# A change to a kernel

A Trainium2 kernel in raw Bass. Each change is traced through the code before it is run; then its result is given, and at the end why.

## The inputs

From the reference program:

~~~python
kernel_name = 'mk_conv_attn_hybrid_d4_conv_nhwc128_2ca581'
~~~

The reference program's inputs, by name, type and shape:

~~~text
x: float32 [4, 48, 48, 128]
L0_conv_in_proj_w: float32 [512, 128]
L0_conv_conv_w: float32 [256, 1, 3, 3]
L0_conv_conv_b: float32 [256]
L0_conv_x_proj_w: float32 [4, 40, 256]
L0_conv_dt_proj_w: float32 [4, 256, 8]
L0_conv_dt_proj_b: float32 [4, 256]
L0_conv_A_logs: float32 [1024, 16]
L0_conv_Ds: float32 [1024]
L0_conv_norm_g: float32 [256]
L0_conv_norm_b: float32 [256]
L0_conv_out_proj_w: float32 [128, 256]
L1_conv_kernel: float32 [3, 3, 128, 128]
L1_conv_bias: float32 [128]
L1_conv_offset_w: float32 [3, 3, 128, 18]
L1_conv_offset_b: float32 [18]
L2_attn_Wq: float32 [128, 128]
L2_attn_bq: float32 [128]
L2_attn_Wk: float32 [128, 128]
L2_attn_bk: float32 [128]
L2_attn_Wv: float32 [128, 128]
L2_attn_bv: float32 [128]
L2_attn_Wo: float32 [128, 128]
L2_attn_bo: float32 [128]
L2_ffn_router_w: float32 [128, 8]
L2_ffn_router_b: float32 [8]
L2_ffn_expert_w: float32 [8, 128, 128]
L2_ffn_expert_b: float32 [8, 128]
L3_attn_Wq: float32 [128, 128]
L3_attn_Wk: float32 [128, 128]
L3_attn_Wv: float32 [128, 128]
L3_ffn_sigma: float32 [16]
L3_ffn_phi: float32 [4096, 16]
L3_ffn_M_u: float32 [4, 3, 128, 128]
L3_ffn_M_phi_plus: float32 [4, 16, 128, 128]
L3_ffn_M_phi_minus: float32 [4, 16, 128, 128]
L3_ffn_log_weights: float32 [4]
L3_ffn_gumbel: float32 [4]
~~~

## The kernel

This version passes the check below. Parts that the changes do not touch are left out, as marked.

~~~python
from contextlib import ExitStack
import numpy as np
import concourse.bass as bass
from concourse import mybir
F32 = mybir.dt.float32
BF16 = mybir.dt.bfloat16
F16 = mybir.dt.float16
I32 = mybir.dt.int32
U32 = mybir.dt.uint32
ALU = mybir.AluOpType
ACT = mybir.ActivationFunctionType
AX = mybir.AxisListType
ds = bass.ds
P = 128
NB, HH, WW, C = 4, 48, 48, 128
L = HH * WW
NT = NB * L
BANK = 512
class Steps:
    def __init__(self, eng, sem, base=0):
        self.eng, self.sem, self.base, self.n = eng, sem, base, 0
    def mark(self, ins):
        ins.then_inc(self.sem, 1)
        self.n += 1
    def wait(self):
        self.eng.wait_ge(self.sem, self.base + self.n)
    def link(self, ins):
        self.mark(ins)
        self.wait()
class Semaphores:
    def __init__(self, nc, ctx, prefix):
        self.nc, self.ctx, self.prefix, self.made = nc, ctx, prefix, []
    def __call__(self, name):
        self.made.append(self.ctx.enter_context(self.nc.semaphore(self.prefix + name)))
        return self.made[-1]
    def clear(self):
        with self.nc.Block() as block:
            @block.gpsimd
            def _(pool):
                for s in self.made:
                    pool.sem_clear(s)
DI, NS, RK, KD = 256, 16, 8, 4
RC = 384
NRC = L // RC
PW = WW + 2
NTE = 5
LB = RC // P
NCH = KD * NRC
NSTEP = NCH * NS
# ... lines 50 to 56 stand in the diff
            return ctx.enter_context(nc.sbuf_tensor("l0_" + name, shape, dt))
        sem = Semaphores(nc, ctx, "l0_")
        ps = w["psum"]
        in_w = sb("in_w", [P, 2 * DI])
        conv_w = sb("conv_w", [P, 2, 9])
        conv_b = sb("conv_b", [P, 2])
        xp_w = sb("xp_w", [P, KD, 2, RK + 2 * NS])
        dtp_w = sb("dtp_w", [64, KD, DI])
        A = sb("A", [P, KD, 2, NS])
        Dk = sb("Dk", [P, KD, 2])
        Dsum = sb("Dsum", [P, 2])
        ng = sb("ng", [P, 2])
        nb = sb("nb", [P, 2])
        out_w = sb("out_w", [P, 2, C])
        ident = sb("ident", [P, P])
        gmat = sb("gmat", [P, P])
        ones_d = sb("ones_d", [P, P])
        diag = sb("diag", [P, 2, NTE, P])
        gnx = sb("gnx", [P, L])
        stats = sb("stats", [P, NRC, 6])
        mv = sb("mv", [P, 2])
        m2 = sb("m2", [P, 2])
        gst = sb("gst", [P, 4])
        xc = sb("xc", [P, 2, L])
        yT = sb("yT", [P, 2, L // P, DI])
        arena = sb("arena", [P, 29688 + 6 * RC])
        def cut(at, n):
            return arena[:, at:at + n]
        xpad = cut(0, 2 * PW * PW).rearrange("p (h y x) -> p h y x", h=2, y=PW)
        sig = cut(2 * PW * PW, 2 * RC).rearrange("p (r l) -> p r l", r=2)
        hbuf = cut(0, NS * RX).rearrange("p (n l) -> p n l", n=NS)
        dtv, dtu = (cut(12384 + 1536 * i, 4 * RC).rearrange("p (r h l) -> p r h l", r=2, h=2) for i in range(2))
        dtuT = cut(15456, 4 * RC).rearrange("p (r t d) -> p r t d", r=2, t=LB)
        soft = cut(16992, 2 * RC).rearrange("p (h l) -> p h l", h=2)
        xT = cut(29688, 6 * RC).rearrange("p (r t d) -> p r t d", r=3, t=LB)
        diagB = cut(19296, 3 * RC).rearrange("p (r t l) -> p r t l", r=3, t=LB)
        decay = cut(20448, NDC * RX).rearrange("p (r l) -> p r l", r=NDC)
        hC = cut(23544, NHC * 2 * RC).rearrange("p (r h l) -> p r h l", r=NHC, h=2)
        Cs = cut(26616, NCS * RC).rearrange("p (r l) -> p r l", r=NCS)
        low = cut(28920, 2 * RC).rearrange("p (r l) -> p r l", r=2)
        BT = sb("BT", [P, 2, LB, NS])
        gate = cut(0, 2 * L).rearrange("p (h l) -> p h l", h=2)
        sq = cut(4608, 4 * RC).rearrange("p (r h l) -> p r h l", r=2, h=2)
        rs = cut(6144, 2 * RC).rearrange("p (r l) -> p r l", r=2)
        xres = cut(6912, L)
        yacc = cut(9216, 2 * L).rearrange("p (h l) -> p h l", h=2)
        s_x, s_a, s_v, s_gm, s_px = (sem(n) for n in ("x_loaded", "act_step", "dve_step", "gn_mean", "xin_made"))
        s_cv, s_cs, s_tap, s_mz = (sem(n) for n in ("conv_made", "conv_summed", "tap_added", "pad_zeroed"))
        scan_sem = Semaphores(nc, ctx, "l0s_")
        s_id, s_rows, s_lo, s_dtp, s_btp, s_bt, s_sf, s_dt, s_du, s_tp, s_tc = (scan_sem(n) for n in (
            "ident_laid", "rows_made", "rows_copied", "dt_projected", "B_turned", "B_copied", "softplus_step", "dt_made",
            "dtu_made", "dtu_turned", "dtu_copied"))
        s_xT, s_dg, s_x2, s_exp, s_scan, s_hc, s_y, s_ye = (scan_sem(n) for n in (
            "input_turned", "B_diagonal", "input_made", "decay_made", "scanned", "hC_made", "y_summed", "y_kept"))
        s_nil, s_cr = scan_sem("nil_columns"), scan_sem("carried")
        s_cw = [scan_sem(f"C_rows_stored_{r}") for r in range(2)]
        s_cl = [scan_sem(f"C_laid_{r}") for r in range(NCS)]
        s_xr, s_st, s_z, s_sg, s_gt, s_mn, s_ce, s_sq, s_vr, s_ln, s_rs, s_sc, s_gy, s_o, s_res = (sem(n) for n in (
            "x_again", "stored", "gate_proj", "gate_sigmoid", "gate_made", "mean", "centred", "squared", "var",
            "log_var", "rstd", "scaled", "gated", "out_made", "residual"))
        s_p1, s_tn, s_td = sem("pe1"), sem("sum_turned"), sem("sum_added")
        s_gs, s_ra = sem("gn_step"), sem("gn_rstd")
        NGS = NRC + 6
        group_ps = ps[:, 6 * BANK:6 * BANK + 2]
        def gn_part(dve, j, i, st):
            if i == 0:
                dve.wait_ge(s_x, 16 * j + 16)
            st.mark(dve.bn_stats(stats[:, i, :], gnx[:, i * RC:(i + 1) * RC]))
        def gn_moments(dve, j, st):
            st.wait()
            dve.tensor_copy(m2[:, 0:1], stats[:, 0, 0:1])
            st.link(dve.bn_aggr(mv[:], stats[:]))
            st.link(dve.tensor_tensor(m2[:, 1:2], mv[:, 0:1], mv[:, 0:1], ALU.mult))
            st.link(dve.tensor_tensor(m2[:, 1:2], m2[:, 1:2], mv[:, 1:2], ALU.add))
            dve.tensor_copy(m2[:, 0:1], mv[:, 0:1]).then_inc(s_gm, 1)
        def gn_variance(dve, j, st):
            dve.wait_ge(s_p1, j + 1)
            st.link(dve.tensor_copy(gst[:, 0:2], group_ps))
            st.link(dve.tensor_tensor(gst[:, 2:3], gst[:, 0:1], gst[:, 0:1], ALU.mult))
            dve.tensor_tensor(gst[:, 3:4], gst[:, 1:2], gst[:, 2:3], ALU.subtract).then_inc(s_gm, 1)
# ... lines 137 to 150 left out
        with nc.Block() as block:
            loads = [(in_w[:], w["in_w"]), (conv_w[:], w["conv_w"]), (conv_b[:], w["conv_b"]), (xp_w[:], w["xp_w"]),
                     (dtp_w[32:33 + RK], w["dtp_w"]), (A[:], w["A_logs"]), (Dk[:], w["Ds"]),
# ... lines 154 to 188 left out
        for b in range(NB):
            with nc.Block() as block:
                NPB = 2 * NRC
                @block.vector
                def _(dve):
                    st = Steps(dve, s_v, b * NPB)
                    def rows(ap):
                        return ap.rearrange("p (y x) -> p y x", y=8)
# ... lines 197 to 201 left out
                    for n in range(NPB):
# ... lines 203 to 206 left out
                        for t in range(NTE, 9):
                            src = xpad[:, h, 8 * c + t // 3:8 * c + t // 3 + 8, t % 3:t % 3 + WW]
                            if t == NTE:
                                ins = dve.tensor_scalar(rows(xs), src, conv_w[:, h, t:t + 1], conv_b[:, h:h + 1], ALU.mult, ALU.add)
                            else:
                                ins = dve.scalar_tensor_tensor(rows(xs), src, conv_w[:, h, t:t + 1], rows(xs), ALU.mult, ALU.add)
                            ins.then_inc(s_tap, 1)
# ... lines 214 to 225 left out
                    act.preload_act_table_set("sigmoid_and_others")
                    act.wait_ge(s_mz, b + 1)
                    for n in range(NPB):
                        h, c = n // NRC, n % NRC
                        act.wait_ge(s_px, b * NPB + n + 1)
                        at.mark(act.activation(xpad[:, h, 1 + 8 * c:9 + 8 * c, 1:1 + WW],
                                               ps[:, BANK * (1 + n % 3):BANK * (1 + n % 3) + RC].rearrange("p (y x) -> p y x", y=8),
                                               ACT.Copy))
                    for n in range(NPB):
                        h, c = n // NRC, n % NRC
                        act.wait_ge(s_cs, b * NPB + n + 1)
                        if n >= 2:
                            act.wait_ge(s_v, b * NPB + n - 1)
                        at.mark(act.activation(sig[:, n % 2, :], xc[:, h, c * RC:(c + 1) * RC], ACT.Sigmoid))
                @block.gpsimd
                def _(pool):
                    pool.memset(xpad[:, :, 0:PW:PW - 1, :], 0.0)
                    pool.memset(xpad[:, :, 1:PW - 1, 0:PW:PW - 1], 0.0).then_inc(s_mz, 1)
                    pool.wait_ge(s_st, (b + 1) * NRC * 16)
                @block.tensor
                def _(pe):
                    pe.wait_ge(s_gs, b * NGS + NGS)
                    for n in range(NPB):
                        h, c = n // NRC, n % NRC
                        if n >= 3:
                            pe.wait_ge(s_a, b * 2 * NPB + n - 2)
                        pe.matmul(ps[:, BANK * (1 + n % 3):BANK * (1 + n % 3) + RC], in_w[:, h * P:(h + 1) * P],
                                  gnx[:, c * RC:(c + 1) * RC], start=True, stop=True).then_inc(s_px, 1)
                    pe.wait_ge(s_a, b * 2 * NPB + NPB)
                    for n in range(NPB):
                        h, c = n // NRC, n % NRC
                        if n >= 4:
                            pe.wait_ge(s_cs, b * NPB + n - 3)
                        for t in range(NTE):
                            mm = pe.matmul(ps[:, BANK * (4 + n % 4):BANK * (4 + n % 4) + RC], diag[:, h, t, :],
                                           xpad[:, h, 8 * c + t // 3:8 * c + t // 3 + 8, t % 3:t % 3 + WW],
                                           start=(t == 0), stop=(t == NTE - 1))
                        mm.then_inc(s_cv, 1)
            with nc.Block() as block:
                def chunk(g):
                    k, j = g // NRC, g % NRC
                    col = (NRC - 1 - j) * RC if k >= 2 else j * RC
                    return k, slice(col, col + RC)
                def inputs(g, h):
                    k, cs = chunk(g)
                    if k % 2 == 0:
                        return xc[:, h, cs]
                    return xc[:, h, :].rearrange("p (y x) -> p x y", y=HH)[:, cs.start // HH:cs.stop // HH, :]
                turned = [s for s in range(NSTEP) if s % NS in TURNED]
                straight = [s for s in range(NSTEP) if s % NS not in TURNED]
                rank = {s: i for own in (turned, straight) for i, s in enumerate(own)}
                ident_ps = ps[:, 6 * BANK:6 * BANK + P]
                work = 7 * BANK
                def delta_ps(g, h):
                    o = work if g else 2 * BANK * h
                    return ps[:, o:o + RC]
                def turned_dtu_ps(g):
                    return work if g else 4 * BANK
                x2_ps = [ps[:, 2 * BANK * r + X2_AT:2 * BANK * r + X2_AT + RX] for r in range(2)]
                def half(h):
                    return slice(2 + h * (RC + 2), 2 + h * (RC + 2) + RC)
                def halves(row):
                    return row[:, 2:2 * RC + 6].rearrange("p (h l) -> p h l", h=2)[:, :, 0:RC]
                y_ps = ps[:, 4 * BANK:4 * BANK + LB * DI].rearrange("p (t d) -> p t d", t=LB)
                @block.sync
                def _(sp):
                    def store_C(g):
                        sp.wait_ge(s_lo, g + 1)
                        if g >= 2:
                            sp.wait_ge(s_hc, NS * (g - 1))
                        sp.dma_start(c_rows[g % 2], low[NS:2 * NS, g % 2, :]).then_inc(s_cw[g % 2], 16)
                    store_C(0)
                    for s in range(NSTEP):
                        g = s // NS
                        if s % NS == 8 and g + 1 < NCH:
                            store_C(g + 1)
                        if s % NS == 0:
                            sp.wait_ge(s_cw[g % 2], 16 * (g // 2 + 1))
                        if s >= NCS:
                            sp.wait_ge(s_hc, s - NCS + 1)
# ... lines 306 to 321 stand in the diff
                        mm.then_inc(s_btp, 1)
                    def delta(g, h):
                        if h and g:
                            pe.wait_ge(s_dt, 2 * g + 1)
                        else:
                            pe.wait_ge(s_lo, g + 1)
                        pe.matmul(delta_ps(g, h), dtp_w[32:33 + RK, g // NRC, h * P:(h + 1) * P], low[32:33 + RK, g % 2, :],
                                  start=True, stop=True).then_inc(s_dtp, 1)
                    def turn_dtu(g, part):
                        if part and g:
# ... lines 332 to 338 stand in the diff
                                mm = pe.transpose(ps[:, o:o + P], dtu[:, g % 2, h, t * P:(t + 1) * P], ident[:])
                        mm.then_inc(s_tp, 1)
                    def make_input(s):
                        n, g = s % NS, s // NS
                        if n == 0:
                            pe.wait_ge(s_tc, 2 * g + 2)
                        if n in TURNED:
                            pe.wait_ge(s_xT, rank[s] + 1)
                        else:
                            pe.wait_ge(s_dg, rank[s] + 1)
                        if s >= 2:
                            pe.wait_ge(s_scan, s - 1)
                        for h in range(2):
                            for t in range(LB):
                                o = 2 * BANK * (s % 2) + X2_AT + half(h).start + t * P
                                if n in TURNED:
                                    mm = pe.transpose(ps[:, o:o + P], xT[:, rank[s] % 3, t, h * P:(h + 1) * P], ident[:])
                                else:
                                    mm = pe.matmul(ps[:, o:o + P], dtuT[:, g % 2, t, h * P:(h + 1) * P], diagB[:, rank[s] % 3, t, :],
                                                   start=True, stop=True)
                        mm.then_inc(s_x2, 1)
                    def sum_states(s):
                        n, g = s % NS, s // NS
                        pe.wait_ge(s_hc, s + 1)
                        if n == 0 and g:
                            pe.wait_ge(s_ye, g)
                        for t in range(LB):
                            for h in range(2):
                                mm = pe.matmul(y_ps[:, t, h * P:(h + 1) * P], hC[:, s % NHC, h, t * P:(t + 1) * P], ident[:],
                                               start=(n == 0 and h == 0 and t % 2 == 0), stop=(n == NS - 1), is_transpose=True,
# ... lines 369 to 382 stand in the diff
                            turn_dtu(g, 1)
                    pe.transpose(ident_ps, ident[:], ident[:]).then_inc(s_id, 1)
                    for slot in range(NS):
# ... lines 386 to 394 stand in the diff
                    for s in range(NSTEP - 3, NSTEP):
                        sum_states(s)
                @block.scalar
                def _(act):
                    act.preload_act_table_set("natural_log_exp_and_others")
                    def copy_rows(g):
                        act.wait_ge(s_rows, g + 1)
                        if g >= 2:
                            act.wait_ge(s_cw[g % 2], 16 * (g // 2))
                        act.activation(low[0:RK + 2 * NS, g % 2, :], ps[0:RK + 2 * NS, work:work + RC], ACT.Copy).then_inc(s_lo, 1)
                    def copy_B(g):
                        act.wait_ge(s_btp, g + 1)
                        act.activation(BT[:, g % 2].rearrange("p t n -> p (t n)"), ps[:, work + RC:work + RC + LB * NS],
                                       ACT.Copy).then_inc(s_bt, 1)
                    def softplus(g, h):
                        n = 2 * g + h
                        act.wait_ge(s_dtp, n + 1)
                        act.activation(soft[:, h, :], delta_ps(g, h), ACT.Abs).then_inc(s_sf, 1)
                        act.wait_ge(s_sf, 3 * n + 1)
                        act.activation(soft[:, h, :], soft[:, h, :], ACT.Exp, scale=-1.0).then_inc(s_sf, 1)
                        act.wait_ge(s_sf, 3 * n + 2)
                        act.activation(soft[:, h, :], soft[:, h, :], ACT.Ln, bias=1.0).then_inc(s_sf, 1)
                    def copy_dtu(g, part):
                        act.wait_ge(s_tp, 2 * g + part + 1)
                        t, m = ((0, 2), (2, 1))[part]
                        o = turned_dtu_ps(g) + (0 if g else t * DI)
                        act.activation(dtuT[:, g % 2, t:t + m, :].rearrange("p t d -> p (t d)"), ps[:, o:o + m * DI],
                                       ACT.Copy).then_inc(s_tc, 1)
                    def turned_input(s):
                        n, g, i = s % NS, s // NS, rank[s]
                        act.wait_ge(s_bt, g + 1)
                        act.wait_ge(s_tc, 2 * g + 2)
                        if i >= 3:
                            act.wait_ge(s_x2, turned[i - 3] + 1)
                        for t in range(LB):
                            ins = act.activation(xT[:, i % 3, t, :], dtuT[:, g % 2, t, :], ACT.Copy, scale=BT[:, g % 2, t, n:n + 1])
                        ins.then_inc(s_xT, 1)
                    def decays(s):
                        n, g = s % NS, s // NS
                        if n == 0:
                            act.wait_ge(s_dt, 2 * g + 2)
                        if s >= NDC:
                            act.wait_ge(s_scan, s - NDC + 1)
                        for h in range(2):
                            act.activation(decay[:, s % NDC, half(h)], dtv[:, g % 2, h, :], ACT.Exp,
                                           scale=A[:, g // NRC, h, n:n + 1]).then_inc(s_exp, 1)
                    def keep_y(g):
                        act.wait_ge(s_y, NS * (g + 1))
# ... lines 443 to 456 stand in the diff
                            copy_dtu(g, 1)
                    copy_rows(0)
                    softplus(0, 0)
                    softplus(0, 1)
                    copy_B(0)
                    decays(0)
                    copy_dtu(0, 0)
                    copy_dtu(0, 1)
                    decays(1)
                    for s in range(4):
                        if s % NS in TURNED:
                            turned_input(s)
                    for s in range(NSTEP):
                        if s + 2 < NSTEP:
                            decays(s + 2)
                        g = s // NS - 1
                        if s % NS == 3 and 0 <= g < 2 * NRC:
                            keep_y(g)
                        if s // NS + 1 < NCH:
                            project(s // NS + 1, s % NS)
                        if s + 4 < NSTEP and (s + 4) % NS in TURNED:
                            turned_input(s + 4)
                @block.vector
                def _(dve):
                    def delta(g, h):
                        n = 2 * g + h
                        dve.wait_ge(s_sf, 3 * n + 3)
                        dve.scalar_tensor_tensor(dtv[:, g % 2, h, :], delta_ps(g, h), 0.0, soft[:, h, :], ALU.max, ALU.add).then_inc(s_dt, 1)
                    def diagonal(s):
                        n, g, i = s % NS, s // NS, rank[s]
                        dve.wait_ge(s_bt, g + 1)
                        if i >= 3:
                            dve.wait_ge(s_x2, straight[i - 3] + 1)
                        dve.tensor_tensor(diagB[:, i % 3], ident_ps.unsqueeze(1).broadcast_to([P, LB, P]),
                                          BT[:, g % 2, :, n:n + 1].broadcast_to([P, LB, P]), ALU.mult).then_inc(s_dg, 1)
                    def open_columns(s, turn):
                        back = turn == 1
                        for h in range(2):
                            o = half(h).stop if back else half(h).start - 2
                            dve.memset(x2_ps[s % 2][:, o:o + 1], 0.0 if back else 1.0)
                            ins = dve.memset(x2_ps[s % 2][:, o + 1:o + 2], 1.0 if back else 0.0)
                        ins.then_inc(s_nil, 1)
                        dve.wait_ge(s_nil, 2 * turn + s % 2 + 1)
                    def scan(s):
                        n, g = s % NS, s // NS
                        run = slice(2 * RC + 5, 1, -1) if g // NRC >= 2 else slice(0, 2 * RC + 4)
                        if s >= NS:
                            dve.wait_ge(s_hc, s - NS + 1)
                        dve.wait_ge(s_exp, 2 * s + 2)
                        dve.wait_ge(s_x2, s + 1)
                        dve.wait_ge(s_cr, s + 1)
                        if s % (NSTEP // 2) < 2:
                            open_columns(s, s // (NSTEP // 2))
                        dve.tensor_tensor_scan(hbuf[:, n, run], decay[:, s % NDC, run],
                                               x2_ps[s % 2][:, run], 0.0, ALU.mult, ALU.add).then_inc(s_scan, 1)
                    def add_y(g):
                        dve.wait_ge(s_y, NS * (g + 1))
                        k, cs = chunk(g)
# ... lines 515 to 523 stand in the diff
                        project(0, slot)
                    for s in range(2):
                        if s % NS not in TURNED:
                            diagonal(s)
                    for s in range(NSTEP):
                        if s + 2 < NSTEP and (s + 2) % NS not in TURNED:
                            diagonal(s + 2)
                        scan(s)
                        if s // NS + 1 < NCH:
                            project(s // NS + 1, s % NS)
                        g = s // NS - 1
                        if s % NS == 2 and g >= 2 * NRC:
                            add_y(g)
# ... lines 537 to 550 stand in the diff
                        n, g = s % NS, s // NS
                        back = g // NRC >= 2
                        zero_at, at = (half(0).stop + 1, half(0).stop) if back else (half(0).start - 2, half(0).start - 1)
                        end = half(0).start if back else half(0).stop - 1
                        if s % (NSTEP // 2) < NDC:
                            pool.memset(pair(decay[:, s % NDC, :], zero_at), 0.0)
                        if g % NRC == 0:
                            ins = pool.memset(pair(decay[:, s % NDC, :], at), 0.0)
# ... lines 559 to 565 stand in the diff
                        pool.wait_ge(s_scan, s + 1)
                        if s + 3 < NSTEP:
                            carry(s + 3)
                        pool.wait_ge(s_cl[s % NCS], 16 * (s // NCS + 1))
                        if s >= NHC:
# ... lines 571 to 578 stand in the diff
                def _(sp):
                    sp.dma_start(xres, x_in[:, ds(b * L, L)]).then_inc(s_xr, 16)
                    sp.wait_ge(s_z, (b + 1) * NRC)
                    sp.dma_start(gnx[:], w["x_next"][:, ds(b * L, L)]).then_inc(s_x, 16)
                    for c in range(NRC):
                        col = b * L + c * RC
                        sp.wait_ge(s_res, b * NRC + c + 1)
                        sp.dma_start(x_out[:, ds(col, RC)], xres[:, c * RC:(c + 1) * RC]).then_inc(s_st, 16)
                mean_ps = [ps[:, BANK * r:BANK * r + RC] for r in range(2)]
                var_ps = [ps[:, BANK * (2 + r):BANK * (2 + r) + RC] for r in range(2)]
                o_ps = [ps[:, BANK * (4 + r):BANK * (4 + r) + RC] for r in range(2)]
                z_ps = [ps[:, 2 * BANK * r:2 * BANK * (r + 1)].rearrange("p (h l) -> p h l", h=2)[:, :, 0:RC] for r in (2, 3)]
                pieces = [(o, h, c) for o in range(2) for h in range(2) for c in range(NRC)]
                NPC = len(pieces)
                t_ps = [ps[:, BANK * r:BANK * r + RC] for r in range(4)]
                i0 = b * NRC
                @block.vector
                def _(dve):
                    for c in range(NRC):
                        for i in range(c * NPC // NRC, (c + 1) * NPC // NRC):
                            o, h, m = pieces[i]
                            cs = slice(m * RC, (m + 1) * RC)
                            dve.wait_ge(s_tn, b * NPC + i + 1)
                            if o == 0:
                                dve.scalar_tensor_tensor(yacc[:, h, cs], xc[:, h, cs], Dsum[:, h:h + 1], t_ps[i % 4], ALU.mult, ALU.add).then_inc(s_td, 1)
                            else:
                                own = yacc[:, h, :].rearrange("p (y x) -> p x y", y=HH)[:, cs.start // HH:cs.stop // HH, :]
                                dve.wait_ge(s_td, b * NPC + (h + 1) * NRC)
                                dve.tensor_tensor(own, own, t_ps[i % 4].rearrange("p (x y) -> p x y", y=HH), ALU.add).then_inc(s_td, 1)
                        cs = slice(c * RC, (c + 1) * RC)
                        dve.wait_ge(s_sg, i0 + c + 1)
                        dve.tensor_tensor(gate[:, :, cs], gate[:, :, cs], z_ps[c % 2], ALU.mult).then_inc(s_gt, 1)
                    def scale(c):
                        cs = slice(c * RC, (c + 1) * RC)
                        dve.wait_ge(s_rs, i0 + c + 1)
                        for h in range(2):
                            dve.scalar_tensor_tensor(yacc[:, h, cs], yacc[:, h, cs], ng[:, h:h + 1], rs[:, c % 2, :], ALU.mult, ALU.mult).then_inc(s_sc, 1)
                        for h in range(2):
                            dve.wait_ge(s_sc, (i0 + c) * 2 + h + 1)
                            dve.scalar_tensor_tensor(yacc[:, h, cs], yacc[:, h, cs], nb[:, h:h + 1], gate[:, h, cs], ALU.add, ALU.mult).then_inc(s_gy, 1)
                    def residual(c):
                        cs = slice(c * RC, (c + 1) * RC)
                        if c == 0:
                            dve.wait_ge(s_xr, 16 * b + 16)
                        dve.wait_ge(s_o, i0 + c + 1)
                        dve.tensor_tensor(xres[:, cs], xres[:, cs], o_ps[c % 2], ALU.add).then_inc(s_res, 1)
                    st = Steps(dve, s_gs, (b + 1) * NGS)
                    for c in range(NRC + 3):
                        if c < NRC:
                            cs = slice(c * RC, (c + 1) * RC)
                            dve.wait_ge(s_mn, i0 + c + 1)
                            dve.tensor_tensor(yacc[:, :, cs], yacc[:, :, cs], mean_ps[c % 2].unsqueeze(1).broadcast_to([P, 2, RC]),
                                              ALU.subtract).then_inc(s_ce, 1)
                        if c < NRC:
                            gn_part(dve, b + 1, c, st)
                        if c == NRC:
                            gn_moments(dve, b + 1, st)
                        if c == NRC + 1:
                            gn_variance(dve, b + 1, st)
                        if 2 <= c <= NRC + 1:
                            scale(c - 2)
                        if c == NRC + 2:
                            gn_scale(dve, b + 1, st)
                        if c >= 3:
                            residual(c - 3)
                @block.scalar
                def _(act):
                    act.preload_act_table_set("sigmoid_and_others")
                    for c in range(NRC):
                        act.wait_ge(s_z, i0 + c + 1)
                        act.activation(gate[:, :, c * RC:(c + 1) * RC], z_ps[c % 2], ACT.Sigmoid).then_inc(s_sg, 1)
                    act.preload_act_table_set("natural_log_exp_and_others")
                    for c in range(NRC + 1):
                        if c < NRC:
                            act.wait_ge(s_ce, i0 + c + 1)
                            if c >= 2:
                                act.wait_ge(s_vr, i0 + c - 1)
                            act.activation(sq[:, c % 2], yacc[:, :, c * RC:(c + 1) * RC], ACT.Square).then_inc(s_sq, 1)
                        if c:
                            d = c - 1
# ... lines 659 to 729 left out
def layers12(nc, x_in, w, wa, wm, tables):
    with ExitStack() as ctx:
# ... lines 732 to 734 left out
        ps = w["psum"]
# ... lines 736 to 744 left out
        gpad = sb("gpad", [P, HH + 2, WW + 2])
# ... lines 746 to 810 left out
        with nc.Block() as block:
            @block.sync
            def _(sp):
# ... lines 814 to 825 left out
                for b in range(NB):
                    for q in range(4):
# ... lines 828 to 831 left out
                        for x, n in ((0, 2 - dx), (50 - dx, 1 + dx)):
                            sp.dma_start(grids[b][2 - dy:2 - dy + HH, x:x + n, q, :],
                                         zero[0:HH, 0:n * C].rearrange("p (x c) -> p x c", x=n)).then_inc(s_zd, 16)
# ... lines 835 to 844 left out
            def _(dve):
# ... lines 846 to 860 left out
                def scale(b):
# ... lines 862 to 866 left out
                    dve.tensor_copy(gpad[:, 1:1 + HH, 1:1 + WW], gx[:].rearrange("p (y x) -> p y x", y=HH)).then_inc(s_gx, 1)
                def add_offsets(b, m):
                    dve.wait_ge(s_po, b * NPR + m + 1)
                    dst = offs[:, m * PR * WW:(m + 1) * PR * WW].rearrange("p (y x) -> p y x", y=PR)
                    for t in range(3):
                        src = prep[32 * t:32 * t + 2 * TAPS, 0:PR * (WW + 2)].rearrange("p (y x) -> p y x", y=PR)[:, :, t:t + WW]
                        if t:
                            dve.wait_ge(s_oc, (b * NPR + m) * 2 + t)
                            ins = dve.tensor_tensor(dst, dst, src, ALU.add)
                        else:
                            ins = dve.tensor_scalar(dst, src, off_b[:, 0:1], None, ALU.add)
                        ins.then_inc(s_oc if t < 2 else s_ao, 1)
# ... lines 879 to 881 left out
                def corners(b):
                    dve.wait_ge(s_ao2, b + 1)
                    sx.link(dve.tensor_scalar(near[:], near[:], -2.0, float(HH), ALU.max, ALU.min))
# ... lines 885 to 896 left out
                def prepare(b, slot):
                    if slot == 0:
                        statistics(b)
                    elif slot == 1:
                        variance(b)
                    elif slot == 2:
                        scale(b)
                    elif 3 <= slot < 3 + NPR:
                        add_offsets(b, slot - 3)
                    elif slot == 11:
                        copy_offsets(b)
                    elif slot == 12:
                        corners(b)
                    elif slot == 13:
# ... lines 911 to 937 left out
                def add_state(j, c):
                    if c == 0:
                        return dve.tensor_copy(kvs[:], state_ps)
                    ins = dve.tensor_tensor(kvs[:], kvs[:], state_ps, ALU.add)
                    if c == NCW - 1:
                        sv.link(ins)
                        dve.tensor_tensor(kvm[:], kvs[:, 0:C], heads[:], ALU.mult)
                        ins = dve.tensor_scalar(ksm[:], heads[:], kvs[:, C:C + 1], None, ALU.mult)
                    return ins
# ... lines 947 to 985 left out
                def take(k):
# ... lines 987 to 1003 left out
                    if j is not None:
# ... lines 1005 to 1029 left out
                        elif 32 <= r < 34:
# ... lines 1031 to 1076 left out
            def _(pe):
                def early(b, slot, n):
# ... lines 1079 to 1083 left out
                    elif 3 <= slot < 3 + NPR:
# ... lines 1085 to 1093 left out
                    elif slot == 3 + NPR:
# ... lines 1095 to 1210 left out
            def _(act):
# ... lines 1212 to 1222 left out
                def prepare(b, slot):
                    if slot == 1:
                        rstd(b)
                    elif 3 <= slot < 3 + NPR:
# ... lines 1227 to 1285 left out
def normalize(nc, ctx, sem, name, ps, src, dst, ones_c, eps, n=NCK, width=BANK):
# ... lines 1287 to 1341 left out
        ps = w["psum"]
# ... lines 1343 to 1485 left out
        ps = w["psum"]
# ... lines 1487 to 1622 left out
def layer3_attention(nc, w):
    with ExitStack() as ctx:
# ... lines 1625 to 1627 left out
        ps = w["psum"]
# ... lines 1629 to 1635 left out
        S = sb("S", [P, 3, L])
# ... lines 1637 to 1689 left out
        with nc.Fori(0, NB) as b:
            with nc.Block() as block:
# ... lines 1692 to 1700 left out
                def _(pe):
                    pe.wait_ge(s_xb, b + 1)
                    for n in range(NPJ):
                        if 4 <= n < 4 + 2 * NRC:
                            pe.wait_ge(s_pl, b * 2 * NRC + n - 3)
                        elif n >= 4:
# ... lines 1707 to 1870 left out
def layer3_spectral(nc, w, f_scr, f_sum, out):
    with ExitStack() as ctx:
# ... lines 1873 to 1875 left out
        ps = w["psum"]
# ... lines 1877 to 2050 left out
        for b in range(NB):
# ... lines 2052 to 2060 left out
            with nc.Block() as block:
# ... lines 2062 to 2083 left out
                def _(pe):
                    for n in range(NXG):
# ... lines 2086 to 2088 left out
                        elif n < 2 * LB + 2:
# ... lines 2090 to 2092 left out
                        elif n == NXG - 1:
# ... lines 2094 to 2112 left out
            with nc.Block() as block:
# ... lines 2114 to 2240 left out
                def _(dve):
                    def mix_step(kk, i, r, step, total):
# ... lines 2243 to 2253 left out
                        for z in range(2):
                            own, weight = Wm[:, r, z, m], mweight[:, ds(kk, 1), z, m:m + 1]
                            if m == 0:
                                ins = dve.tensor_scalar(own, own, weight, None, ALU.mult)
                            else:
                                ins = dve.scalar_tensor_tensor(own, own, weight, Wm[:, r, z, m - 1], ALU.mult, ALU.add)
                            ins.then_inc(s_mm, 1)
# ... lines 2261 to 2449 left out
            nc.psum_tensor("psum", [P, 8 * BANK], F32) as psum:
# ... lines 2451 to 2471 left out
def kernel(**inputs):
# ... lines 2473 to 2475 left out
    arrays = lay_out(inputs)
    arrays["x"] = np.asarray(inputs["x"]).reshape(NT, C).T
# ... lines 2478 to 2490 left out
    return np.ascontiguousarray(got.T).reshape(NB, HH, WW, C)
~~~

## The check

Each version is built for the chip and then run in the instruction-level simulator with its race detector on. The run must end, and the outputs must be finite and agree with the reference within bounds. A version can fail by a data race, a semaphore race, a deadlock, NaN or inf, wrong values, a read of memory that it has not written, or a refusal by the build. The simulator fills memory that was never written with NaN and refuses most reads of bytes that still belong to an earlier tile. The race detector takes semaphore waits and drains, with what follows from them, as order. Queue order serves between TensorE's matmuls and transposes, except in the row-tile case below; on another engine it does not order a compute instruction's write after an earlier compute instruction's read, whatever the distance. It also counts as data races, when nothing orders them, two engines on one PSUM bank and 32-partition quadrant, reads included; two matmuls from different row tiles of one tiling mode into one bank and quadrant; and two Pool instructions in which different Q7 cores both read or both write the same 16 partitions, the cores being counted from each operand's start partition. A wait on an engine's compute instruction covers its earlier compute instructions. Most reads of SBUF or PSUM bytes last written under another tensor's name are refused, padding included.

## Change 1, to the kernel above

~~~diff
--- before.py
+++ after.py
@@ -50,7 +50,7 @@
 NCS, NDC, NHC = 6, 4, 4
 RX = 2 * RC + 6
 X2_AT = BANK - RC - 4
-TURNED = (1, 2, 3, 6, 8, 11, 13, 14)
+TURNED = (1, 2, 3, 6, 9, 12, 13, 14)
 def layer0(nc, x_in, w, x_out, c_rows):
     with ExitStack() as ctx:
         def sb(name, shape, dt=F32):
@@ -306,16 +306,14 @@
                         sp.dma_start(Cs[:, s % NCS, :], c_rows[g % 2, s % NS:s % NS + 1, :].broadcast_to([P, RC])).then_inc(s_cl[s % NCS], 16)
                 @block.tensor
                 def _(pe):
-                    def rows(g):
-                        if g:
+                    def rows(g, h):
+                        if h == 0 and g:
                             pe.wait_ge(s_tc, 2 * g)
-                        k = g // NRC
-                        for h in range(2):
-                            mm = pe.matmul(ps[0:RK + 2 * NS, work:work + RC], xp_w[:, k, h, :], inputs(g, h), start=(h == 0), stop=(h == 1))
-                        mm.then_inc(s_rows, 1)
+                        mm = pe.matmul(ps[0:RK + 2 * NS, work:work + RC], xp_w[:, g // NRC, h, :], inputs(g, h), start=(h == 0), stop=(h == 1))
+                        if h == 1:
+                            mm.then_inc(s_rows, 1)
                     def turn_B(g):
-                        if g:
-                            pe.wait_ge(s_dt, 2 * g + 2)
+                        pe.wait_ge(s_lo, g + 1)
                         for t in range(LB):
                             o = work + RC + t * NS
                             mm = pe.transpose(ps[:, o:o + NS], low[0:NS, g % 2, t * P:(t + 1) * P], ident[0:NS, 0:NS])
@@ -332,7 +330,7 @@
                             pe.wait_ge(s_tc, 2 * g + 1)
                         else:
                             pe.wait_ge(s_bt, g + 1)
-                            pe.wait_ge(s_du, g + 1)
+                            pe.wait_ge(s_du, 2 * g + 2)
                         for t in ((0, 1), (2,))[part]:
                             for h in range(2):
                                 o = turned_dtu_ps(g) + (t % 2 if g else t) * DI + h * P
@@ -369,14 +367,14 @@
                                                skip_group_check=True)
                         mm.then_inc(s_y, 1)
                     def project(g, slot):
-                        if slot == 0:
-                            rows(g)
-                        elif slot == 2:
+                        if slot < 2:
+                            rows(g, slot)
+                        elif slot == 3:
                             delta(g, 0)
-                        elif slot == 5:
+                        elif slot == 4:
+                            turn_B(g)
+                        elif slot == 6:
                             delta(g, 1)
-                        elif slot == 8:
-                            turn_B(g)
                         elif slot == 10:
                             turn_dtu(g, 0)
                         elif slot == 12:
@@ -386,9 +384,11 @@
                         project(0, slot)
                     make_input(0)
                     for s in range(NSTEP):
+                        if s % NS == 2 and s >= 3:
+                            sum_states(s - 3)
                         if s + 1 < NSTEP:
                             make_input(s + 1)
-                        if s >= 3:
+                        if s % NS != 2 and s >= 3:
                             sum_states(s - 3)
                         if s // NS + 1 < NCH:
                             project(s // NS + 1, s % NS)
@@ -443,14 +443,14 @@
                         k, cs = chunk(g)
                         act.activation(yT[:, k, cs.start // P:cs.stop // P, :], y_ps, ACT.Copy).then_inc(s_ye, 1)
                     def project(g, slot):
-                        if slot == 1:
+                        if slot == 2:
                             copy_rows(g)
-                        elif slot == 3:
+                        elif slot == 4:
                             softplus(g, 0)
-                        elif slot == 6:
+                        elif slot == 5:
+                            copy_B(g)
+                        elif slot == 7:
                             softplus(g, 1)
-                        elif slot == 9:
-                            copy_B(g)
                         elif slot == 11:
                             copy_dtu(g, 0)
                         elif slot == 13:
@@ -515,9 +515,9 @@
                         own = yT[:, k - 2, cs.start // P:cs.stop // P, :]
                         dve.tensor_tensor(own, own, y_ps, ALU.add).then_inc(s_ye, 1)
                     def project(g, slot):
-                        if slot == 4:
+                        if slot == 5:
                             delta(g, 0)
-                        elif slot == 7:
+                        elif slot == 8:
                             delta(g, 1)
                     dve.wait_ge(s_id, 1)
                     for slot in range(NS):
@@ -537,14 +537,12 @@
                     add_y(NCH - 1)
                 @block.gpsimd
                 def _(pool):
-                    def delta_u(g):
-                        for h in range(2):
-                            pool.wait_ge(s_dt, 2 * g + h + 1)
-                            out, src = dtu[:, g % 2, h, :], dtv[:, g % 2, h, :]
-                            if g // NRC % 2:
-                                out, src = (a.rearrange("p (x y) -> p x y", y=HH) for a in (out, src))
-                            ins = pool.tensor_tensor(out, src, inputs(g, h), ALU.mult)
-                        ins.then_inc(s_du, 1)
+                    def delta_u(g, h):
+                        pool.wait_ge(s_dt, 2 * g + h + 1)
+                        out, src = dtu[:, g % 2, h, :], dtv[:, g % 2, h, :]
+                        if g // NRC % 2:
+                            out, src = (a.rearrange("p (x y) -> p x y", y=HH) for a in (out, src))
+                        pool.tensor_tensor(out, src, inputs(g, h), ALU.mult).then_inc(s_du, 1)
                     def pair(row, o):
                         return row[:, o:o + RC + 3:RC + 2]
                     def carry(s):
@@ -559,7 +557,8 @@
                         else:
                             ins = pool.tensor_copy(pair(decay[:, s % NDC, :], at), pair(hbuf[:, n, :], end))
                         ins.then_inc(s_cr, 1)
-                    delta_u(0)
+                    for h in range(2):
+                        delta_u(0, h)
                     for s in range(3):
                         carry(s)
                     for s in range(NSTEP):
@@ -571,8 +570,8 @@
                             pool.wait_ge(s_y, s - NHC + 1)
                         pool.tensor_tensor(hC[:, s % NHC], halves(hbuf[:, s % NS, :]), Cs[:, s % NCS, :].unsqueeze(1).broadcast_to([P, 2, RC]),
                                            ALU.mult).then_inc(s_hc, 1)
-                        if s % NS == 7 and s // NS + 1 < NCH:
-                            delta_u(s // NS + 1)
+                        if s % NS in (5, 8) and s // NS + 1 < NCH:
+                            delta_u(s // NS + 1, s % NS // 8)
             scan_sem.clear()
             with nc.Block() as block:
                 @block.sync
~~~

### Trace

1. Hunks in order.
 - `TURNED`: slots 8, 11 become 9, 12. Touches `rank`, `xT`, `diagB`, `s_xT`, `s_dg`.
 - PE `rows(g, h)`: one matmul per call, bank 7 columns 0..383, `s_rows` on h=1. `turn_B` now waits only `s_lo`; bank 7 columns 384..431.
 - `turn_dtu`: waits `s_du >= 2g+2`.
 - PE `project`: rows at slots 0 and 1, delta h0 at 3, turn_B at 4, delta h1 at 6.
 - PE main loop: at slot 2, `sum_states(s-3)` precedes `make_input(s+1)`.
 - ACT `project`: copy_rows 2, softplus h0 4, copy_B 5, softplus h1 7.
 - DVE `project`: delta h0 at 5, h1 at 8.
 - Pool: `delta_u(g, h)`, one `s_du` increment each, called twice before the loop and at slots 5 and 8.

2. TURNED lists. Turned is 1,2,3,6,9,12,13,14 and straight is 0,4,5,7,8,10,11,15, eight each. `turned_input(9)` has local rank 4 and waits for input 2, which PE makes long before. `turned_input(12)` waits for 3, 13 for 6, and 14 for 9. At ACT trip 10, input 9 was issued in PE trip 8. `diagonal(8)` has rank 4 and waits for input 4. `diagonal(11)`, rank 6, waits for 7. In the prologue turned 1, 2, 3 and diagonal 0 are made. Each ring of three is guarded by `s_x2`, so nothing is found here.

3. Split rows. Does another bank 7 write fall between the two halves, spoiling the accumulation? For g=1, h=0 runs at PE trip 0 and h=1 at trip 1. Between them come `make_input` (banks 0-3) and `sum_states` (banks 4, 5). The h=0 wait `s_tc >= 2g` covers the previous `copy_dtu(g-1, 1)`. ACT reads after `s_rows >= g+1`, raised only on h=1. The sum is whole.

4. `s_du` counts. Chunk 0 gives 2 before the loop; chunk g gives 2g+1 at slot 5 and 2g+2 at slot 8, since `5 // 8` is 0 and `8 // 8` is 1. `turn_dtu` at slot 10 waits 2g+2. The values match, and `s_dt` 2g+1 and 2g+2 come from DVE trips 5 and 8.

5. Does the slot 2 reorder deadlock? `sum_states` of the prior slot 15 needs `s_hc` from the pool, which needs scan 15, whose input is already made. DVE `add_y` at slot 2 and ACT `keep_y` at slot 3 wait for that sum, which PE now issues earlier. No cycle forms. copy_rows at ACT slot 2 needs PE trip 1; softplus h0 at 4 needs PE trip 3; PE delta h1 at 6 needs DVE trip 5. Progress holds.

6. Bank 7, the removed wait. The old `turn_B` for g>0 had `pe.wait_ge(s_dt, 2 * g + 2)`, so both softplus reads and both DVE delta reads of bank 7 were over. The new one has `pe.wait_ge(s_lo, g + 1)`, which covers only copy_rows. For g=0 the deltas sit in banks 0 and 2 (`2 * BANK * h`), so bank 7 holds only rows, and `s_lo >= 1` covers its reader. For g>=1, `delta_ps` returns `work`, bank 7.

7. Take g=1. PE trip 3 issues `delta(1, 0)` into bank 7 columns 0..383 and raises `s_dtp` to 3. ACT trip 4 does `act.wait_ge(s_dtp, n + 1)` with n=2, that is 3, then Abs reads `delta_ps(1, 0)`, bank 7, all 128 partitions. PE trip 4 issues `turn_B(1)`: three transposes of `low[0:16, ...]` writing 128 partitions, columns 384..431 of bank 7. Columns are disjoint, but bank and quadrants are the same. The Trainium skill's PSUM page says a collision goes by bank and quadrant, with disjoint columns no protection.

8. Does some other wait order turn_B after Abs? PE trip 4 before turn_B: `make_input(5)` waits `s_dg` for slot 5 (DVE trip 3) and `s_scan >= 4`; `sum_states(1)` waits `s_hc >= 2`. Scan 3 needs `s_exp >= 8`, made by `decays(3)` in ACT trip 1. The `s_hc` chain runs through scan, carry and the C loads. None needs ACT trip 4. Does some wait order Abs after turn_B instead? Before Abs, ACT trip 4 runs `decays(6)`, waiting `s_scan >= 3`; the last PE signal needed is `s_dtp = 3`, given in trip 3. turn_B's own signal `s_btp` is waited on only in copy_B at ACT slot 5. The pair is unordered both ways.

9. DVE at trip 5 reads bank 7 in `delta(1, 0)` after `s_sf >= 9`. That follows Abs, Exp and Ln of ACT trip 4, not turn_B. Scan 5 needs `s_x2 >= 6`, from `make_input(5)`, issued before turn_B in PE trip 4. So turn_B against this DVE read is unordered as well.

10. ACT copy_B at slot 5 reads bank 7 columns 384..431. Is it ordered with DVE `delta(1, 0)`, which also reads the bank? copy_B waits `s_btp >= 2` only, and DVE waits only for the preceding softplus. Two engines reading one bank counts too. PE `delta(1, 1)` at trip 6 waits `s_dt >= 3`, which says nothing of copy_B; `make_input(7)` needs a DVE diagonal and `s_scan >= 6`, whose decays precede copy_B in ACT trip 5. That is another unordered pair.

11. Other moved items. The reads of `BT` for chunk g-2 are over, through inputs PE consumed. `low[g % 2]` is rewritten under the existing `s_cw` wait and later than PE's old reads. Transposes at 384..431 leave the delta data bytes alone, so values could stay right in a simulator without collision effects. Pool operands are SBUF as before, so the build has nothing new to refuse.

12. Weighing. The prologue and chunk 0 are sound. At chunk 1, the first trips of the scan block, PE's turn_B write and ACT's Abs read share bank 7 with no order, and the DVE read and copy_B pairs follow. The missing order does not depend on the schedule, since no chain of waits joins them. No deadlock or wrong count competes. The forecast is a data race, a PSUM bank conflict in bank 7.

Verdict before the run: it fails with a data race (chance of passing: 4 in 100).

### Result

The version failed with a data race.

~~~text
PsumBankConflict: PSUM bank conflict (core 0): PE WRITE(psum) and the earlier Activation READ(psum) both use PSUM bank 7, partitions 0-31, and nothing orders them: the earlier instruction is Activation instruction #65 and engine PE is only synchronized with Activation instructions through #57.
Prior Instruction I-7692 : ACT Activation wait:S[l0s_dt_projected]>=3 out=[dt.float32@l0_arena_set+16992:[[31992, 128], [1, 384]]] in=[dt.float32@psum_set+3584:[[4096, 128], [1, 384]], 0, 1, 0] func=ActivationFunctionType.Abs  update:S[l0s_softplus_step]++1
Current Instruction I-1429 :  PE Matmult wait:S[l0s_rows_copied]>=2 out=[dt.float32@psum_set+3968:[[4096, 128], [1, 16]]] in=[dt.float32@l0_ident_set:[[128, 16], [1, 16]], dt.float32@l0_arena_set+29304:[[31992, 16], [1, 128]]] start_tensor_calc=True stop_tensor_calc=True is_transpose=True tile_size=(32, 128) tile_position=(0, 0) 
~~~

## Trying a fix

Step 7 found it: Activation #65 is the Abs waiting `s_dtp` 3, and the transpose waiting `s_lo` 2 is `turn_B(1)`. Step 10 gives the second slip. `turn_B` needs `s_dt`, covering both delta readers; `delta(g, 1)` needs `s_bt`.

~~~diff
--- before.py
+++ after.py
@@ -314,4 +314,6 @@
                             mm.then_inc(s_rows, 1)
                     def turn_B(g):
+                        if g:
+                            pe.wait_ge(s_dt, 2 * g + 1)
                         pe.wait_ge(s_lo, g + 1)
                         for t in range(LB):
@@ -322,4 +324,5 @@
                         if h and g:
                             pe.wait_ge(s_dt, 2 * g + 1)
+                            pe.wait_ge(s_bt, g + 1)
                         else:
                             pe.wait_ge(s_lo, g + 1)
~~~

Bank 7 becomes a chain: delta h0, Abs, DVE read, `turn_B`, `copy_B`, delta h1. The waits also separate the row tiles at partitions 0 and 32. The new risk is deadlock: PE trip 4 waits for DVE trip 5, but `make_input(5)` is issued first, and ACT trip 4 needs only `s_dtp` from PE trip 3. `copy_B` in ACT trip 5 precedes PE trip 6. Chunk 0 keeps its waits, so a pass is likely. Chance of passing: 91 in 100.

The patched version passed the check.

The run confirms that both waits satisfy the check together; neither was tested alone, and the patched version was not run on a chip. The patch cures the fault and keeps every slot. It holds PE trip 4 in `turn_B` until the DVE read of trip 5. The forecast's "needs only `s_dtp`" holds for PE signals; `decays(6)` in ACT trip 4 also waits for `s_scan`.

## Why change 1 failed

The deciding rule, no two engines at once on one bank and quadrant even at disjoint columns, stands on the Trainium skill's PSUM page. For a TensorE write against another engine's read, that page records error 1004 and wrong data in the read, so a run on a chip can go wrong; this kernel was not run on one. Before the change, `pe.wait_ge(s_dt, 2 * g + 2)` put both softplus reads and both DVE delta reads ahead of `turn_B`.

The trace in hindsight. The forecast was right. Step 3 errs in one detail that changes nothing: for g=1 no `sum_states` runs between the two halves, since PE trip 1 fails `s >= 3`. Steps 6 to 8 decided it and hold: the removed `s_dt` wait, the shared bank 7, and the search for another chain in both directions. Steps 9 and 10 named further pairs: `turn_B` against the DVE delta read, `copy_B` against that read, and `copy_B` against PE's `delta(1, 1)`. The message does not name them; they follow from the printed waits, and no run showed them. The trace did not ask about row tiles: `turn_B` reads `low` from partition 0 and `delta` from partition 32, both into bank 7, where queue order does not serve. The patched version orders all of these pairs.

To carry over. When a TensorE write to PSUM is moved earlier and its wait is swapped for one on its data source, list every read or write by another engine in that bank and the same 32-partition quadrants, at any column, and every TensorE write there from another row tile of the same tiling mode. Check that some chain of waits or explicit drains orders each of them before or after the moved write. Then check in the same way that the reader of the moved write is ordered against the other accesses, the next write among them.
